# First full version of a two-phase raw-engine kernel: conditioned channel mix, top-2 routing through a DRAM slot table, then grouped expert products with split weights and scatter-add

A Trainium2 kernel in raw Bass, reviewed for correctness before it was run.

## The reference

~~~python
import numpy as np
import jax
import jax.numpy as jnp
def _softmax(x, axis=-1):
    return jax.nn.softmax(x, axis=axis)
def _gelu(x):
    return jax.nn.gelu(x, approximate=True)
def _silu(x):
    return jax.nn.silu(x)
def _sigmoid(x):
    return jax.nn.sigmoid(x)
def _layernorm(x, axis=-1, eps=1e-05):
    m = jnp.mean(x, axis=axis, keepdims=True)
    v = jnp.var(x, axis=axis, keepdims=True)
    return (x - m) / jnp.sqrt(v + eps)
def _scatter_add(tgt, idx, src, axis=0):
    return tgt.at[idx].add(src)
def _segment_sum(src, seg, n):
    return jax.ops.segment_sum(src, seg, n)
kernel_name = 'mk_adaln_ffn_d1_seqx_r4_611d1b'
def setup_inputs(seed: int=0):
    np.random.seed(seed)
    _w = jnp.asarray
    def _rec_inputs():
        import jax
        import jax.numpy as jnp
        _rk = jax.random.key(seed)
        x = -7.109e-05 + 0.9999 * jax.random.normal(jax.random.fold_in(_rk, 1), (64, 64, 1024), jnp.float32)
        _lenS = 64 - jax.random.randint(jax.random.fold_in(_rk, 7), (64,), 0, max(1, 64 // 4) + 1, jnp.int32)
        _lenS2 = 64 - jax.random.randint(jax.random.fold_in(_rk, 8), (64,), 0, max(1, 64 // 4) + 1, jnp.int32)
        itok_B_0_15 = jax.random.randint(jax.random.fold_in(_rk, 11), (64,), 0, 16, jnp.int32)
        return (x, itok_B_0_15)
    x, itok_B_0_15 = _rec_inputs()
    def _L0_cond_setup():
        import jax, jax.numpy as jnp
        import numpy as np
        NUM_CONDITIONS = 16
        IN_CH = 64
        OUT_CH = 64
        B = 64
        T = 1024
        key = jax.random.key(seed)
        k_x, k_w, k_c = jax.random.split(key, 3)
        x = jax.random.normal(k_x, (B, IN_CH, T), dtype=jnp.float32)
        bound = float(np.sqrt(6.0 / IN_CH))
        weights = jax.random.uniform(k_w, (NUM_CONDITIONS, IN_CH, OUT_CH), dtype=jnp.float32, minval=-bound, maxval=bound)
        condition = jax.random.randint(k_c, (B,), 0, NUM_CONDITIONS, dtype=jnp.int64)
        return {'x': x, 'weights': weights, 'condition': condition}
    _L0_cond_all = _L0_cond_setup()
    _L0_cond_in = {k: v for k, v in _L0_cond_all.items() if k in ('weights',)}
    del _L0_cond_all
    def _L0_ffn_setup():
        import jax, jax.numpy as jnp
        import numpy as np
        TOP_K = 2
        key = jax.random.key(seed)
        k0, k1, k2 = jax.random.split(key, 3)
        B, S, D, H, E = (4, 512, 1024, 1024, 8)
        sc = 1.0 / np.sqrt(D).astype(np.float32)
        x = jax.random.normal(k0, (B, S, D), dtype=jnp.float32)
        W_gate = jax.random.normal(k1, (D, E), dtype=jnp.float32) * sc
        b_gate = jnp.zeros((E,), dtype=jnp.float32)
        W_e = jax.random.normal(k2, (E, D, H), dtype=jnp.float32) * sc
        b_e = jnp.zeros((E, H), dtype=jnp.float32)
        return {'x': x, 'W_gate': W_gate, 'b_gate': b_gate, 'W_e': W_e, 'b_e': b_e}
    _L0_ffn_all = _L0_ffn_setup()
    _L0_ffn_in = {k: v for k, v in _L0_ffn_all.items() if k in ('W_gate', 'b_gate', 'W_e', 'b_e')}
    del _L0_ffn_all
    return {'x': x, 'itok_B_0_15': itok_B_0_15, 'L0_cond_weights': _L0_cond_in['weights'], 'L0_ffn_W_gate': _L0_ffn_in['W_gate'], 'L0_ffn_b_gate': _L0_ffn_in['b_gate'], 'L0_ffn_W_e': _L0_ffn_in['W_e'], 'L0_ffn_b_e': _L0_ffn_in['b_e']}
def reference(x, itok_B_0_15, L0_cond_weights, L0_ffn_W_gate, L0_ffn_b_gate, L0_ffn_W_e, L0_ffn_b_e):
    import jax
    import jax.numpy as jnp
    def _L0_cond_ref(x, weights, condition):
        import jax, jax.numpy as jnp
        import numpy as np
        NUM_CONDITIONS = 16
        IN_CH = 64
        OUT_CH = 64
        B = 64
        T = 1024
        W = weights[condition]
        return jnp.einsum('bct,bcd->bdt', x, W)
    def _L0_ffn_ref(x, W_gate, b_gate, W_e, b_e):
        import jax, jax.numpy as jnp
        import numpy as np
        TOP_K = 2
        logits = x @ W_gate + b_gate
        _, top_idx = jax.lax.top_k(logits, TOP_K)
        y_all = jax.nn.relu(jnp.einsum('bsd,edh->bseh', x, W_e) + b_e)
        y = jnp.take_along_axis(y_all, top_idx[..., None], axis=2)
        return y.mean(axis=2)
    x = x + _L0_ffn_ref(_L0_cond_ref(x, L0_cond_weights, itok_B_0_15), L0_ffn_W_gate, L0_ffn_b_gate, L0_ffn_W_e, L0_ffn_b_e)
    return x
_drawn_inputs = setup_inputs
def setup_inputs(seed=0):
    import zlib
    import numpy as np
    out = dict(_drawn_inputs(seed))
    spreads = {'L0_ffn_b_gate': (0.0, 0.1), 'L0_ffn_b_e': (0.0, 0.1)}
    factors = {}
    for name, (base, spread) in spreads.items():
        noise = np.random.default_rng([zlib.crc32(name.encode()), seed]).standard_normal(out[name].shape)
        drawn = base * np.exp(spread * noise) if base else spread * noise
        out[name] = jnp.asarray(drawn.astype(out[name].dtype))
    for name, factor in factors.items():
        out[name] = (out[name] * factor).astype(out[name].dtype)
    return out
~~~

## The kernel

A first version; none has passed the check yet.

The kernel computes the conditioned mix as block-diagonal fp32 matmuls, gates every token in fp32, and places each token's two choices in a per-expert slot table in DRAM, using prefix counts made by matmul. A second phase walks 71 expert-pure tiles of 128 slots: it gathers rows, transposes them, and multiplies by expert weights as three float32r products of hi/lo halves. It then adds the bias, applies a halved ReLU and accumulates into an output that already holds x. Within each phase the ordering between engines is by hand-written semaphores with counts computed from loop registers, so that loads, splits, matmuls and scatters overlap.

~~~python
from contextlib import ExitStack
import numpy as np
import concourse.bass as bass
from concourse import mybir
from concourse.alu_op_type import AluOpType as ALU
P = 128
F32, F32R, BF16 = mybir.dt.float32, mybir.dt.float32r, mybir.dt.bfloat16
I32, U32 = mybir.dt.int32, mybir.dt.uint32
ACTF = mybir.ActivationFunctionType
AX = mybir.AxisListType
BANK = 512
class Chain:
    def __init__(self, eng, sem):
        self.eng, self.sem, self.base, self.n = eng, sem, 0, 0
    def turn(self, base):
        self.base, self.n = base, 0
    def __call__(self, ins):
        self.n += 1
        ins.then_inc(self.sem, 1)
        self.eng.wait_ge(self.sem, self.base + self.n)
def build(nc, x, itok, cond_w, gate_w, gate_b, exp_w, exp_b, out, y_dram, table):
    B, C, D = x.shape
    NCOND = cond_w.shape[0]
    E, _, H = exp_w.shape
    TOK = B * C
    PAIR = P // C
    KD = D // P
    NH = H // BANK
    NTILE = TOK // P
    G = 8
    NG = NTILE // G
    TPE = TOK // P
    NT = 2 * TOK // P + E - 1
    COLS = E * TPE
    ACOLS = COLS + TPE + E
    RAW = 4
    SLOTW = KD * H
    x_rows = x.rearrange("b c t -> (b c) t")
    w_rows = exp_w.rearrange("e (k p) h -> (e k p) h", p=P)
    with ExitStack() as both:
        def sb(ctx, name, shape, dt=F32):
            return ctx.enter_context(nc.sbuf_tensor(name, shape, dt))
        def pb(ctx, name, shape, dt=F32):
            return ctx.enter_context(nc.psum_tensor(name, shape, dt))
        def sem(name):
            return both.enter_context(nc.semaphore(name))
        raw = sb(both, "raw", [P, RAW, H])
        ident = sb(both, "ident", [P, P])
        idx_all = sb(both, "idx_all", [P, ACOLS], U32)
        tile_e = sb(both, "tile_e", [1, NT], I32)
        tile_s = sb(both, "tile_s", [1, NT], I32)
        tile_c = sb(both, "tile_c", [1, NT], I32)
        s_raw = [sem(f"s_raw{i}") for i in range(RAW)]
        s_dve = sem("s_dve")
        s_split = sem("s_split")
        s_sp = sem("s_sp")
        s_step = sem("s_step")
        def load_chunk(sp, row, k):
            sp.dma_start(raw[:, k % RAW, :], w_rows[bass.ds(row, P), :]).then_inc(s_raw[k % RAW], 16)
        with ExitStack() as ph:
            xs = sb(ph, "xs", [P, G, D])
            ys = sb(ph, "ys", [P, G, D])
            yT = sb(ph, "yT", [P, 2, KD, P])
            bd = sb(ph, "bd", [P, G, P])
            cw = sb(ph, "cw", [P, NCOND, C])
            cond = sb(ph, "cond", [1, B], I32)
            wg = sb(ph, "wg", [P, KD, E])
            gb = sb(ph, "gb", [P, E])
            zero = sb(ph, "zero", [P, D])
            spare = sb(ph, "spare", [P, COLS], U32)
            before = sb(ph, "before", [P, P], BF16)
            ones = sb(ph, "ones", [P, P], BF16)
            ones_f = sb(ph, "ones_f", [P, P])
            rev_i = sb(ph, "rev_i", [P, E], I32)
            rev = sb(ph, "rev", [P, E])
            it_i = sb(ph, "it_i", [1, NT], I32)
            it_f = sb(ph, "it_f", [1, NT])
            tok8 = sb(ph, "tok8", [P, G], U32)
            L = sb(ph, "L", [P, G, E])
            L2 = sb(ph, "L2", [P, G, E])
            eq = sb(ph, "eq", [P, G, E])
            top = sb(ph, "top", [P, G])
            w12 = sb(ph, "w12", [P, 2, G])
            oh = sb(ph, "oh", [P, 2, G, E])
            mask = sb(ph, "mask", [P, G, E], BF16)
            seen = sb(ph, "seen", [P, G + 1, E], BF16)
            picked = sb(ph, "picked", [P, 2, G, E])
            rank_f = sb(ph, "rank_f", [P, 2, G])
            rank = sb(ph, "rank", [P, 2, G], I32)
            hi_i = sb(ph, "hi_i", [P, 2, G], I32)
            lo_i = sb(ph, "lo_i", [P, 2, G], I32)
            adr_i = sb(ph, "adr_i", [P, 2, G], I32)
            e12 = sb(ph, "e12", [P, 2, G])
            adr = sb(ph, "adr", [P, 2, G], U32)
            cnt_f = sb(ph, "cnt_f", [1, E])
            cnt_i = sb(ph, "cnt_i", [1, E], I32)
            ntile_i = sb(ph, "ntile_i", [1, E], I32)
            ntile = sb(ph, "ntile", [1, E])
            base = sb(ph, "base", [1, E])
            jump = sb(ph, "jump", [1, E])
            ge = sb(ph, "ge", [1, NT, E - 1])
            gej = sb(ph, "gej", [1, NT, E - 1])
            sums = sb(ph, "sums", [1, 2, NT])
            psY = [pb(ph, f"psY{i}", [P, D]) for i in range(2)]
            psT = pb(ph, "psT", [P, KD, P])
            psG = pb(ph, "psG", [P, BANK])
            psR = pb(ph, "psR", [P, BANK])
            s_xin = [sem(f"s_xin{i}") for i in range(G)]
            s_xout = [sem(f"s_xout{i}") for i in range(G)]
            s_yout = [sem(f"s_yout{i}") for i in range(G)]
            s_par = sem("s_par")
            s_spare = sem("s_spare")
            s_cond = sem("s_cond")
            s_const = sem("s_const")
            s_clr = sem("s_clr")
            s_bd = sem("s_bd")
            s_y = sem("s_y")
            s_yc = sem("s_yc")
            s_t = sem("s_t")
            s_tc = sem("s_tc")
            s_g = sem("s_g")
            s_L = sem("s_L")
            s_mask = sem("s_mask")
            s_rank = sem("s_rank")
            s_adr = sem("s_adr")
            s_sc = sem("s_sc")
            s_scd = sem("s_scd")
            s_tok = sem("s_tok")
            s_cnt = sem("s_cnt")
            s_tab = sem("s_tab")
            with nc.Block() as block:
                @block.sync
                def _(sp):
                    sp.dma_start(cond[:, :], itok).then_inc(s_cond, 16)
                    for i in range(PAIR):
                        sp.dma_start(cw[C * i:C * (i + 1), :, :],
                                     cond_w.rearrange("n c d -> c n d")).then_inc(s_par, 16)
                    def load(row, s):
                        sp.dma_start(xs[:, s, :], x_rows[bass.ds(row, P), :]).then_inc(s_xin[s], 16)
                    for s in range(G):
                        load(s * P, s)
                        if s == 0:
                            sp.dma_start(wg[:, :, :], gate_w.rearrange("(k p) e -> p k e", p=P)).then_inc(s_par, 16)
                            sp.dma_start(gb[:, :], gate_b.partition_broadcast(P)).then_inc(s_par, 16)
                    def turn(g, more):
                        for s in range(G + G // 2):
                            if s < G:
                                sp.wait_ge(s_xin[s], g * 16 + 16)
                                sp.dma_start(out[bass.ds((g * G + s) * P, P), :], xs[:, s, :]).then_inc(s_xout[s], 16)
                            r = s - G // 2
                            if more and r >= 0:
                                sp.wait_ge(s_y, (g * G + r + 1) + G)
                                sp.wait_ge(s_xout[r], g * 16 + 16)
                                sp.sem_inc(s_sp, 1)
                                load(((g + 1) * G + r) * P, r)
                    with sp.Fori(0, NG - 1, 1) as g:
                        turn(g, True)
                    turn(NG - 1, False)
                    for k in range(RAW):
                        load_chunk(sp, k * P, k)
                    for s in range(G):
                        sp.wait_ge(s_xout[s], 16 * NG)
                @block.gpsimd
                def _(pool):
                    own = Chain(pool, s_clr)
                    own(nc.gpsimd.memset(bd[:, :, :], 0.0))
                    own(nc.gpsimd.memset(ident[:, :], 0.0))
                    nc.gpsimd.memset(ones[:, :], 1.0)
                    own(nc.gpsimd.memset(ones_f[:, :], 1.0))
                    nc.gpsimd.iota(tok8[:, :], pattern=[[P, G]], base=0, channel_multiplier=1)
                    nc.gpsimd.affine_select(out=ident[:, :], in_=ident[:, :], compare_op=ALU.not_equal, fill=1.0,
                                            base=0, pattern=[[-1, P]], channel_multiplier=1)
                    own(nc.gpsimd.affine_select(out=before[:, :], in_=ones_f[:, :], compare_op=ALU.is_gt, fill=0.0,
                                                base=0, pattern=[[1, P]], channel_multiplier=-1))
                    nc.gpsimd.iota(rev_i[:, :], pattern=[[-1, E]], base=E, channel_multiplier=0)
                    nc.gpsimd.iota(it_i[:, :], pattern=[[1, NT]], base=0, channel_multiplier=0)
                    nc.gpsimd.iota(spare[:, :], pattern=[[0, COLS]], base=TOK, channel_multiplier=1)
                    nc.gpsimd.iota(idx_all[:, :], pattern=[[0, ACOLS]], base=TOK, channel_multiplier=1)
                    own(nc.gpsimd.memset(zero[:, :], 0.0))
                    pool.sem_inc(s_const, 1)
                    pool.sem_inc(s_scd, 1)
                    pool.dma_start(table.rearrange("(p c) o -> p (c o)", p=P), spare[:, :]).then_inc(s_spare, 16)
                    pool.dma_start(y_dram[TOK:TOK + P, :], zero[:, :]).then_inc(s_spare, 16)
                    pool.dma_start(out[TOK:TOK + P, :], zero[:, :]).then_inc(s_spare, 16)
                    pool.wait_ge(s_cond, 16)
                    pool.wait_ge(s_par, 16 * (PAIR + 2))
                    def diagonals(g, first=False):
                        for s in range(G):
                            if not first:
                                pool.wait_ge(s_y, g * G + s + 1)
                            for i in range(PAIR):
                                c = pool.value_load(cond[0:1, bass.ds((g * G + s) * PAIR + i, 1)],
                                                    min_val=0, max_val=NCOND - 1)
                                rows = slice(C * i, C * (i + 1))
                                last = nc.gpsimd.tensor_copy(bd[rows, s, C * i:C * (i + 1)],
                                                             cw[rows, bass.ds(c, 1), :].rearrange("p o c -> p (o c)"))
                                last.then_inc(s_bd, 1)
                        pool.wait_ge(s_bd, (g + 1) * (G * PAIR))
                    def scatters(g):
                        pool.wait_ge(s_adr, g + 1)
                        pool.sem_inc(s_step, 1)
                        for r in range(2):
                            for s in range(G):
                                pool.indirect_dma_start(
                                    out=table, out_offset=bass.IndirectOffsetOnAxis(ap=adr[:, r, s:s + 1], axis=0),
                                    in_=tok8[:, s:s + 1], in_offset=None).then_inc(s_sc, 16)
                        pool.wait_ge(s_sc, g * (16 * 2 * G) + 16 * 2 * G)
                        pool.sem_inc(s_scd, 1)
                        nc.gpsimd.tensor_scalar(tok8[:, :], tok8[:, :], G * P, None, ALU.add).then_inc(s_tok, 1)
                        pool.wait_ge(s_tok, g + 1)
                    diagonals(0, first=True)
                    pool.wait_ge(s_spare, 48)
                    with pool.Fori(0, NG - 1, 1) as g:
                        diagonals(g + 1)
                        scatters(g)
                    scatters(NG - 1)
                    pool.dma_start(idx_all[:, 0:COLS], table.rearrange("(p c) o -> p (c o)", p=P)).then_inc(s_tab, 16)
                    pool.wait_ge(s_tab, 16)
                @block.tensor
                def _(pe):
                    pe.sem_inc(s_y, G)
                    pe.sem_inc(s_g, 2)
                    pe.wait_ge(s_const, 1)
                    pe.wait_ge(s_par, 16 * (PAIR + 2))
                    def product(g, s):
                        n = g * G + s
                        pe.wait_ge(s_xin[s], g * 16 + 16)
                        pe.wait_ge(s_bd, (n + 1) * PAIR)
                        pe.wait_ge(s_yc, n + 1)
                        for h in range(D // BANK):
                            last = nc.tensor.matmul(psY[s % 2][:, h * BANK:(h + 1) * BANK], bd[:, s, :],
                                                    xs[:, s, h * BANK:(h + 1) * BANK], start=True, stop=True)
                        last.then_inc(s_y, 1)
                    def transposes(g, s):
                        n = g * G + s
                        pe.wait_ge(s_yc, n + 3)
                        pe.wait_ge(s_tc, n + 1)
                        for k in range(KD):
                            last = nc.tensor.transpose(psT[:, k, :], ys[:, s, k * P:(k + 1) * P], ident[:, :])
                        last.then_inc(s_t, 1)
                    def gate(g, s):
                        n = g * G + s
                        if s == 0:
                            pe.wait_ge(s_L, g + 1)
                        pe.wait_ge(s_tc, n + 2)
                        for k in range(KD):
                            last = nc.tensor.matmul(psG[:, s * E:(s + 1) * E], yT[:, s % 2, k, :], wg[:, k, :],
                                                    start=(k == 0), stop=(k == KD - 1))
                        last.then_inc(s_g, 1)
                    with pe.Fori(0, NG, 1) as g:
                        for s in range(G + 2):
                            if s < G:
                                product(g, s)
                            if 1 <= s <= G:
                                transposes(g, s - 1)
                            if s >= 2:
                                gate(g, s - 2)
                        pe.wait_ge(s_mask, g + 1)
                        nc.tensor.matmul(psR[:, 0:G * E], before[:, :], mask[:, :, :].rearrange("p g e -> p (g e)"),
                                         start=True, stop=False)
                        nc.tensor.matmul(psR[:, 0:G * E], ones[:, :],
                                         seen[:, 0:G, :].rearrange("p g e -> p (g e)"),
                                         start=False, stop=True).then_inc(s_rank, 1)
                    nc.tensor.matmul(psG[:, 0:E], ones[:, :], seen[:, G, :], start=True, stop=True).then_inc(s_cnt, 1)
                @block.scalar
                def _(act):
                    act.sem_inc(s_yc, 2)
                    def turn(g, first=False):
                        for s in range(G):
                            n = g * G + s
                            act.wait_ge(s_y, n + 1 + G)
                            if not first:
                                act.wait_ge(s_yout[s], g * 16)
                            nc.scalar.copy(ys[:, s, :], psY[s % 2][:, :]).then_inc(s_yc, 1)
                            act.wait_ge(s_yc, n + 3)
                            act.dma_start(y_dram[bass.ds(n * P, P), :], ys[:, s, :]).then_inc(s_yout[s], 16)
                    turn(0, first=True)
                    with act.Fori(1, NG, 1) as g:
                        turn(g)
                    for s in range(G):
                        act.wait_ge(s_yout[s], 16 * NG)
                @block.vector
                def _(dve):
                    own = Chain(dve, s_dve)
                    V = nc.vector
                    dve.sem_inc(s_tc, 1)
                    dve.sem_inc(s_L, 1)
                    dve.wait_ge(s_const, 1)
                    V.tensor_copy(it_f[:, :], it_i[:, :])
                    V.tensor_copy(rev[:, :], rev_i[:, :])
                    own(V.memset(seen[:, :, :], 0.0))
                    dve.wait_ge(s_par, 16 * (PAIR + 2))
                    def bc(ap, shape):
                        return ap.to_broadcast(shape)
                    STEPS = 32
                    start = own.n
                    GE = [P, G, E]
                    with dve.Fori(0, NG, 1) as g:
                        own.turn(g * STEPS + start)
                        for s in range(G):
                            n = g * G + s
                            dve.wait_ge(s_t, n + 1)
                            dve.wait_ge(s_g, n + 1)
                            V.tensor_copy(yT[:, s % 2, :, :], psT[:, :, :]).then_inc(s_tc, 1)
                        dve.wait_ge(s_g, g * G + G + 2)
                        V.tensor_tensor(L[:, :, :], psG[:, 0:G * E].rearrange("p (g e) -> p g e", e=E),
                                        gb[:, :].unsqueeze(1).to_broadcast(GE), ALU.add).then_inc(s_L, 1)
                        dve.wait_ge(s_L, g + 2)
                        revb = rev[:, :].unsqueeze(1).to_broadcast(GE)
                        src = L
                        for r in range(2):
                            own(V.tensor_reduce(top[:, :], src[:, :, :], AX.X, ALU.max))
                            own(V.tensor_tensor(eq[:, :, :], src[:, :, :],
                                                top[:, :].unsqueeze(2).to_broadcast(GE), ALU.is_ge))
                            own(V.tensor_tensor(eq[:, :, :], eq[:, :, :], revb, ALU.mult))
                            own(V.tensor_reduce(w12[:, r, :], eq[:, :, :], AX.X, ALU.max))
                            own(V.tensor_tensor(oh[:, r, :, :], w12[:, r, :].unsqueeze(2).to_broadcast(GE), revb,
                                                ALU.is_equal))
                            if r == 0:
                                own(V.scalar_tensor_tensor(L2[:, :, :], oh[:, 0, :, :], -3.0e38, L[:, :, :],
                                                           ALU.mult, ALU.add))
                                src = L2
                        own(V.tensor_tensor(mask[:, :, :], oh[:, 0, :, :], oh[:, 1, :, :], ALU.add))
                        own(V.tensor_copy(seen[:, 0, :], seen[:, G, :]))
                        for s in range(G):
                            own(V.tensor_tensor(seen[:, s + 1, :], seen[:, s, :], mask[:, s, :], ALU.add))
                        dve.sem_inc(s_mask, 1)
                        dve.wait_ge(s_rank, g + 1)
                        own(V.tensor_tensor(picked[:, :, :, :], oh[:, :, :, :],
                                            psR[:, 0:G * E].rearrange("p (g e) -> p g e", e=E).unsqueeze(1)
                                            .to_broadcast([P, 2, G, E]), ALU.mult))
                        own(V.tensor_reduce(rank_f[:, :, :], picked[:, :, :, :], AX.X, ALU.add))
                        own(V.tensor_copy(rank[:, :, :], rank_f[:, :, :]))
                        own(V.tensor_scalar(hi_i[:, :, :], rank[:, :, :], 7, None, ALU.logical_shift_right))
                        own(V.tensor_scalar(lo_i[:, :, :], rank[:, :, :], P - 1, None, ALU.bitwise_and))
                        own(V.tensor_scalar(e12[:, :, :], w12[:, :, :], -TPE, E * TPE, ALU.mult, ALU.add))
                        own(V.tensor_tensor(e12[:, :, :], e12[:, :, :], hi_i[:, :, :], ALU.add))
                        dve.wait_ge(s_scd, g + 1)
                        own(V.scalar_tensor_tensor(adr[:, :, :], lo_i[:, :, :], COLS, e12[:, :, :],
                                                   ALU.mult, ALU.add))
                        dve.sem_inc(s_adr, 1)
                        assert own.n <= STEPS, own.n
                        if own.n < STEPS:
                            dve.sem_inc(s_dve, STEPS - own.n)
                    own.turn(NG * STEPS + start)
                    dve.wait_ge(s_cnt, 1)
                    own(V.tensor_scalar(cnt_f[:, :], psG[0:1, 0:E], P - 1, None, ALU.add))
                    own(V.tensor_copy(cnt_i[:, :], cnt_f[:, :]))
                    own(V.tensor_scalar(ntile_i[:, :], cnt_i[:, :], 7, None, ALU.logical_shift_right))
                    V.tensor_copy(ntile[:, :], ntile_i[:, :])
                    own(V.memset(base[:, :], 0.0))
                    for e in range(1, E):
                        own(V.tensor_tensor(base[:, e:e + 1], base[:, e - 1:e], ntile[:, e - 1:e], ALU.add))
                    own(V.tensor_scalar(jump[:, :], ntile[:, :], -1.0, TPE, ALU.mult, ALU.add))
                    SH = [1, NT, E - 1]
                    own(V.tensor_tensor(ge[:, :, :], it_f[:, :].unsqueeze(2).to_broadcast(SH),
                                        base[:, 1:E].unsqueeze(1).to_broadcast(SH), ALU.is_ge))
                    own(V.tensor_tensor(gej[:, :, :], ge[:, :, :], jump[:, 0:E - 1].unsqueeze(1).to_broadcast(SH),
                                        ALU.mult))
                    own(V.tensor_reduce(sums[:, 0, :], ge[:, :, :], AX.X, ALU.add))
                    own(V.tensor_reduce(sums[:, 1, :], gej[:, :, :], AX.X, ALU.add))
                    own(V.tensor_copy(tile_e[:, :], sums[:, 0, :]))
                    own(V.tensor_tensor(tile_c[:, :], sums[:, 1, :], it_f[:, :], ALU.add))
                    own(V.tensor_scalar(tile_s[:, :], sums[:, 0, :], 2.0, E, ALU.add, ALU.min))
        with ExitStack() as ph:
            w_hi = sb(ph, "w_hi", [P, 2 * SLOTW], F32R)
            w_lo = sb(ph, "w_lo", [P, 2 * SLOTW], F32R)
            bias = sb(ph, "bias", [P, 2 * H])
            NY = 2
            yg = sb(ph, "yg", [P, NY, D])
            a_hi = sb(ph, "a_hi", [P, 2, D], F32R)
            a_lo = sb(ph, "a_lo", [P, 2, D], F32R)
            o_sb = sb(ph, "o_sb", [P, 2, H])
            idx_g = sb(ph, "idx_g", [P, 2], U32)
            idx_s = sb(ph, "idx_s", [P, 2], U32)
            psT = [pb(ph, f"psT2{i}", [P, D]) for i in range(2)]
            psO = [pb(ph, f"psO{i}", [P, H]) for i in range(2)]
            s_bias = sem("s_bias")
            s_hi = sem("s_hi")
            s_yg = [sem(f"s_yg{i}") for i in range(2)]
            s_ix = sem("s_ix")
            s_tr = sem("s_tr")
            s_ahi = sem("s_ahi")
            s_alo = sem("s_alo")
            s_mm = sem("s_mm")
            s_bo = sem("s_bo")
            s_out = sem("s_out")
            s_add = sem("s_add")
            with nc.Block() as block:
                @block.sync
                def _(sp):
                    def expert(e, first):
                        for k in range(first, KD):
                            sp.wait_ge(s_split, e * KD + k - RAW + 1)
                            sp.sem_inc(s_sp, 1)
                            load_chunk(sp, e * D + k * P, k)
                        sp.wait_ge(s_split, e * KD + 1)
                        sp.sem_inc(s_sp, 1)
                        sp.dma_start(bias[:, bass.ds((e % 2) * H, H)],
                                     exp_b[bass.ds(e, 1), :].rearrange("o h -> (o h)").partition_broadcast(P)
                                     ).then_inc(s_bias, 16)
                    expert(0, RAW)
                    with sp.Fori(1, E, 1) as e:
                        expert(e, 0)
                @block.gpsimd
                def _(pool):
                    cnt = [0]
                    def gather(t, slot, count):
                        c = pool.value_load(tile_c[0:1, bass.ds(t, 1)], min_val=0, max_val=ACOLS - 1)
                        nc.gpsimd.tensor_copy(idx_g[:, slot:slot + 1], idx_all[:, bass.ds(c, 1)]).then_inc(s_ix, 1)
                        pool.wait_ge(s_ix, count + 1)
                        pool.sem_inc(s_step, 1)
                        pool.indirect_dma_start(
                            out=yg[:, slot, :], out_offset=None, in_=y_dram,
                            in_offset=bass.IndirectOffsetOnAxis(ap=idx_g[:, slot:slot + 1], axis=0)
                        ).then_inc(s_yg[slot], 16)
                    def scatter(t, slot, count, first=False):
                        if not first:
                            pool.wait_ge(s_add, t * 16)
                        c = pool.value_load(tile_c[0:1, bass.ds(t, 1)], min_val=0, max_val=ACOLS - 1)
                        nc.gpsimd.tensor_copy(idx_s[:, slot:slot + 1], idx_all[:, bass.ds(c, 1)]).then_inc(s_ix, 1)
                        pool.wait_ge(s_ix, count + 1)
                        pool.wait_ge(s_out, t + 1)
                        pool.sem_inc(s_step, 1)
                        pool.indirect_dma_start(
                            out=out, out_offset=bass.IndirectOffsetOnAxis(ap=idx_s[:, slot:slot + 1], axis=0),
                            in_=o_sb[:, slot, :], in_offset=None, compute_op=ALU.add).then_inc(s_add, 16)
                    gather(0, 0, 0)
                    gather(1, 1, 1)
                    pool.wait_ge(s_tr, 1)
                    gather(2, 0, 2)
                    scatter(0, 0, 3, first=True)
                    with pool.Fori(0, (NT - 3) // 2, 1) as i:
                        for j in range(2):
                            t = i * 2 + (j + 1)
                            pool.wait_ge(s_tr, t + 1)
                            gather(t + 2, (j + 1) % 2, i * 4 + (2 * j + 4))
                            scatter(t, (j + 1) % 2, i * 4 + (2 * j + 5))
                    for t in range(NT - 2, NT):
                        scatter(t, t % 2, 2 * (NT - 3) + 4 + t - (NT - 2))
                    pool.wait_ge(s_add, 16 * NT)
                def split_to(eng, reg, target, body):
                    with eng.While(lambda: eng.snap(reg) < target):
                        body(eng.snap(reg))
                        eng.reg_add(reg, reg, 1)
                def tiles(eng, parts, finish, ahead, reg, split):
                    parts(0, 0)
                    first = eng.value_load(tile_e[0:1, 0:1], min_val=0, max_val=E - 1)
                    split_to(eng, reg, eng.snap(first + 1), split)
                    ahead(0)
                    for v in (1, 2):
                        parts(v, v % 2)
                        finish(v - 1, (v - 1) % 2, True)
                        ahead(v)
                    with eng.Fori(0, (NT - 3) // 2, 1) as i:
                        for j in range(2):
                            v = i * 2 + (3 + j)
                            parts(v, (1 + j) % 2)
                            finish(i * 2 + (2 + j), j, False)
                            ahead(v)
                    finish(NT - 1, (NT - 1) % 2, False)
                @block.tensor
                def _(pe):
                    pe.sem_inc(s_mm, 2)
                    def transposes(t, s):
                        pe.wait_ge(s_yg[s], (t // 2) * 16 + 16)
                        pe.wait_ge(s_alo, t + 1)
                        for k in range(KD):
                            last = nc.tensor.transpose(psT[s][:, k * P:(k + 1) * P], yg[:, s, k * P:(k + 1) * P],
                                                       ident[:, :])
                        last.then_inc(s_tr, 1)
                    def products(t, s):
                        e = pe.value_load(tile_e[0:1, bass.ds(t, 1)], min_val=0, max_val=E - 1)
                        slot = pe.snap((e % 2) * SLOTW)
                        pe.wait_ge(s_alo, t + 3)
                        pe.wait_ge(s_split, (e + 1) * KD)
                        pe.wait_ge(s_bo, t + 1)
                        for k in range(KD):
                            for a, ws in ((a_hi, (w_hi, w_lo)), (a_lo, (w_hi,))):
                                for w in ws:
                                    for h in range(NH):
                                        last = nc.tensor.matmul(
                                            psO[s][:, h * BANK:(h + 1) * BANK], a[:, s, k * P:(k + 1) * P],
                                            w[:, bass.ds(slot + (k * H + h * BANK), BANK)],
                                            start=(k == 0 and a is a_hi and w is w_hi),
                                            stop=(k == KD - 1 and a is a_lo))
                        last.then_inc(s_mm, 1)
                    transposes(0, 0)
                    with pe.Fori(0, (NT - 1) // 2, 1) as i:
                        for j in range(2):
                            t = i * 2 + j
                            transposes(t + 1, (j + 1) % 2)
                            products(t, j)
                    products(NT - 1, 0)
                @block.scalar
                def _(act):
                    reg = act.alloc_register("split_a")
                    act.reg_mov(reg, 0)
                    def split(x):
                        slot = act.snap((x % 2) * SLOTW)
                        for k in range(KD):
                            act.wait_ge(s_raw[k % RAW], x * (16 * KD // RAW) + 16 * (k // RAW + 1))
                            nc.scalar.copy(w_hi[:, bass.ds(slot + k * H, H)], raw[:, k % RAW, :]).then_inc(s_hi, 1)
                    def parts(t, s):
                        act.wait_ge(s_tr, t + 1)
                        act.wait_ge(s_mm, t + 1)
                        nc.scalar.copy(a_hi[:, s, :], psT[s][:, :]).then_inc(s_ahi, 1)
                    def finish(t, s, first):
                        act.wait_ge(s_bo, t + 3)
                        nc.scalar.activation(o_sb[:, s, :], o_sb[:, s, :], ACTF.Relu, scale=0.5).then_inc(s_out, 1)
                    def ahead(t):
                        split_to(act, reg, act.value_load(tile_s[0:1, bass.ds(t, 1)], min_val=0, max_val=E), split)
                    tiles(act, parts, finish, ahead, reg, split)
                @block.vector
                def _(dve):
                    reg = dve.alloc_register("split_v")
                    dve.reg_mov(reg, 0)
                    dve.sem_inc(s_alo, 2)
                    dve.sem_inc(s_bo, 2)
                    def split(x):
                        slot = dve.snap((x % 2) * SLOTW)
                        for k in range(KD):
                            dve.wait_ge(s_raw[k % RAW], x * (16 * KD // RAW) + 16 * (k // RAW + 1))
                            dve.wait_ge(s_hi, x * KD + k + 1)
                            nc.vector.tensor_tensor(w_lo[:, bass.ds(slot + k * H, H)], raw[:, k % RAW, :],
                                                    w_hi[:, bass.ds(slot + k * H, H)],
                                                    ALU.subtract).then_inc(s_split, 1)
                        dve.wait_ge(s_bias, x * 16 + 16)
                    def parts(t, s):
                        dve.wait_ge(s_ahi, t + 1)
                        dve.wait_ge(s_mm, t + 1)
                        nc.vector.tensor_tensor(a_lo[:, s, :], psT[s][:, :], a_hi[:, s, :],
                                                ALU.subtract).then_inc(s_alo, 1)
                    def finish(t, s, first):
                        e = dve.value_load(tile_e[0:1, bass.ds(t, 1)], min_val=0, max_val=E - 1)
                        dve.wait_ge(s_mm, t + 3)
                        if not first:
                            dve.wait_ge(s_add, (t - 1) * 16)
                        nc.vector.tensor_tensor(o_sb[:, s, :], psO[s][:, :], bias[:, bass.ds((e % 2) * H, H)],
                                                ALU.add).then_inc(s_bo, 1)
                    def ahead(t):
                        split_to(dve, reg, dve.value_load(tile_s[0:1, bass.ds(t, 1)], min_val=0, max_val=E), split)
                    tiles(dve, parts, finish, ahead, reg, split)
_INS = ["x", "itok_B_0_15", "L0_cond_weights", "L0_ffn_W_gate", "L0_ffn_b_gate", "L0_ffn_W_e", "L0_ffn_b_e"]
def kernel(**inputs):
    import numpy as _np
    import concourse.bacc as _bacc
    from concourse import mybir as _mybir
    from concourse.bass_utils import run_bass_kernel_spmd as _run
    nc = _bacc.Bacc("TRN2", target_bir_lowering=False, num_devices=1)
    arrays, aps = {}, []
    for name in _INS:
        a = _np.ascontiguousarray(inputs[name])
        if name == "itok_B_0_15":
            a = a.reshape(1, -1)
        arrays[f"in_{name}"] = a
        aps.append(nc.dram_tensor(f"in_{name}", a.shape, _mybir.dt.from_np(a.dtype), kind="ExternalInput").ap())
    batches, channels, features = arrays["in_x"].shape
    experts = arrays["in_L0_ffn_W_e"].shape[0]
    tokens = batches * channels
    out = nc.dram_tensor("out", (tokens + P, features), F32, kind="ExternalOutput").ap()
    y_dram = nc.dram_tensor("y_rows", (tokens + P, features), F32).ap()
    table = nc.dram_tensor("slot_table", (experts * tokens, 1), U32).ap()
    build(nc, *aps, out, y_dram, table)
    r = _run(nc, [arrays], core_ids=[0])
    return r.results[0]["out"][:tokens].reshape(batches, channels, features)
~~~

## The check

The check is the build for the chip, then a run in the instruction-level simulator with its race detector on. The run must end, and the outputs must be finite and agree with the reference within bounds. The ways it can end:

A. it passes
B. a data race: two accesses to the same memory (SBUF, PSUM or DRAM) that nothing orders, a PSUM bank conflict among them
C. a semaphore race: a wait that different increments can meet, or an increment or clear that is not ordered with a wait and can change what the wait sees
D. deadlock or hang: instructions wait on each other for ever, whether the build finds the cycle, the simulator stops, or the run times out
E. NaN or inf turns up in an output or on the way
F. wrong values: finite, but they differ from the reference by more than the check allows
G. a read of memory that was never written or still holds another tile's data, or an access out of bounds
H. the build refuses the kernel: no space, an operand or instruction that the hardware rules do not allow, or a check of the builder such as low-precision accumulation
I. the chip stops the program with an error

## The review, before the run

Sizes: TOK=4096, NTILE=32, G=8, NG=4, COLS=256, ACOLS=296, NT=71, KD=8, RAW=4.

**Space.** Phase 1 uses 2+2+2+1+1 = 8 PSUM banks and phase 2 uses 4×2 = 8. Phase 2 SBUF is about 187 KiB per partition, within the roughly 208 KiB usable. Safe.

**Phase 1 buffers**
- `xs`: the reload waits for `s_y >= (g*G+r+1)+G` (product done) and `s_xout[r]` (store done). `s_y` starts at 8 and product n leaves it at n+9, so the counts match.
- `psY`: product n waits for `s_yc >= n+1`. The start value is 2 and copy n-2 leaves n+1. Safe.
- `ys`: the ACT overwrite waits for `s_yout[s] >= g*16`. Product n also follows the previous group's transposes in PE order. Safe.
- `psT` and `yT`: `s_tc` starts at 1 and `s_g` at 2; waits n+1 and n+1 name copy n-1 and gate n-2. Safe.
- `psG`: gate 0 waits for `s_L >= g+1`. The eight groups in the bank run one after another. The Trainium skill's PSUM page says a first matmul clears bits and not data, so earlier columns survive.
- `mask`, `seen`, `psR`: ordered by `s_mask` and `s_rank`.
- DVE chain: 11+1+1+8+8 = 29 steps, and `sem_inc(s_dve, STEPS - own.n)` adds 3. The next base, (g+1)*32+1, is right.
- Unchained instructions, such as the copy into `ntile`, are followed by a chained one on the same engine.

**Routing.** `before[p,j]=1` for j>p gives an exclusive rank. `seen` reaches at most 32, exact in bf16. `adr = lo*256 + e*32 + hi` is at most 32767. Tie-breaking through `rev` takes the lowest index. Padded tiles reach column 262 at most, inside `idx_all`, and hold distinct spare rows TOK+p. The tile total is at most 71, and `tile_s` always reaches 8, so SP's loop over experts ends.

**Phase 2**
- `raw`: SP waits for `e*KD + k - RAW + 1`, the DVE split of the chunk four earlier. That split waited on ACT through `s_hi`. Each `s_raw` gets 32 per expert, as waited.
- `w_hi`/`w_lo`: the slot for expert x is rewritten in `ahead(t)`, after `finish(t-1)` has seen `products(t-1)` through `s_mm` or `s_bo`. A skipped expert also works, because `ahead(t)` precedes `finish(t)`.
- `bias`: the DMA waits for `s_split >= e*KD+1`, which follows every `finish` of expert e-2.
- `yg`, `idx_g`: reused after `s_tr >= t+1`, which implies the old gather landed.
- `o_sb`, `idx_s`: `s_add >= (t-1)*16` and `t*16` cover scatter t-2 and t-1. Scatter-adds are fully serial, so a token's two additions cannot overlap.
- `s_ix`: 4 + 4*34 = 140, equal to `2*(NT-3)+4`.
- `psT`, `psO`: ACT and DVE reads of one bank are ordered by `s_ahi`; PE writes the other pair.
- Cycles: the gather of t+2 precedes the scatter of t, and PE transposes t+1 before product t. Bias and chunk waits are met by work already issued. No cycle found.

**Numerics.** fp32 gating leaves little chance of a flipped choice among 4096 tokens. Three hi/lo products keep the expert matmul close to fp32. The mask -3e38 stays finite. ReLU with `scale=0.5` gives the mean of two.

**Least trusted place.** `scatters` issues 16 indirect writes to `table` with only one wait, `s_sc >= g*256+256`, at the end. The Trainium skill's DMA page says DMAs in flight are not ordered with each other. The 2048 addresses of a group are distinct because ranks per expert are unique, so no bytes overlap. A detector that charges each scatter with the whole of `table` would still object.

Second come builder rules: register-held offsets in matmul operands, `(t // 2)` and `e % 2` on loop values, and mixed int32/fp32 operands. Shift and mask steps keep int32 on both sides, and each vector instruction has at most one PSUM input.

Chances: A 0.43, B 0.18, C 0.08, D 0.06, E 0.02, F 0.07, G 0.03, H 0.11, I 0.02.

Forecast: A

## The result

The version passed the check.

## Why

The run shows that the build, the race detector and the value check all accepted this version. The reasons below come from the code. No run with a part left out is shown, so every slip named here is not run.

**Slot table.** One group issues 16 indirect writes of 128 addresses into `table`, with one wait at the end, `pool.wait_ge(s_sc, g * (16 * 2 * G) + 16 * 2 * G)`. It asks for the full 256 per group, so no partial count is used. The 2048 addresses differ because ranks per expert are unique: `before` counts lower partitions of the same tile, and `seen[:, 0:G, :]` counts earlier tiles. Had `before` kept its diagonal, every rank would be one too high. Slot 0 of each expert would stay spare, and any of experts 0 to 6 whose count is a non-zero multiple of 128 would lose its last token; expert 7's next column is still walked by a trailing tile. Earlier fills of `table` are ordered by `pool.wait_ge(s_spare, 48)`.

**Scatter-add.** A token sits in two tiles, one per chosen expert, so two adds hit the same `out` row. `pool.wait_ge(s_add, t * 16)` makes them serial. Inside one DMA the indices are unique: a tile holds one expert, a token picks an expert once, and padding goes to row TOK+p. The initial x rows landed before phase 2 through `sp.wait_ge(s_xout[s], 16 * NG)`, which is a wait on SP alone and so relies on the end of the first block joining the engines. Without the `s_add` wait, two adds could be in flight on one row and `idx_s` could change under a running scatter.

**Weight and bias slots.** `ahead(t)` may refill the slot of the expert that tile t-1 used. On DVE, `finish(t-1)` first waits for `s_mm >= t+2`, and product t-1 leaves exactly t+2 from a start of 2. On ACT, `act.wait_ge(s_bo, t + 3)`, called with t-1, gives the same point. For the bias of expert e from 2 on, the chain is: `finish` raises `s_bo`, ACT waits for it before its copies, the copies raise `s_hi`, DVE's split waits for `s_hi`, and SP waits for `s_split`. Calling `ahead(v)` before `finish(v - 1, ...)` would break this and could also overwrite weights in use.

**Increments without data.** `dve.sem_inc(s_mask, 1)` and `dve.sem_inc(s_adr, 1)` are not attached to an instruction. They are sound because each `own(...)` before them already waited for completion. The chain uses 29 steps and tops up 3, so the base `g*32+1` holds on all four trips.

**Loop ends.** There are at most 64+7 = 71 tiles. Tile 70 always has `tile_e` 7, so `tile_s` reaches 8 and all eight experts are split. If the last expert could go unsplit, SP would wait on `s_split` for ever.

**Finite values.** Padded slots read `y_dram[TOK:TOK + P]`, which `zero` filled. Without that store the gather would read rows never written. Padded columns end at 262, below 296.

The evidence does not settle whether the detector compares exact addresses or was satisfied in another way with the 16 unordered writes. Nor does it show the margin of the value check, or any routing pattern beyond the inputs run. An expert with no tokens is argued only from code.

## On a chip

Nothing shown ran on a chip. The table scatters write 4-byte elements, 16 DMAs unordered, and the Trainium skill's page "DMA: Bandwidth & Descriptors" says transfers below 512 B are read-modify-write; it does not say whether distinct neighbouring words in flight are safe, so that point is open. How float32r rounds on the chip, and so the accuracy of the hi/lo products, is not settled by anything shown.

## The review in hindsight

The forecast was right. The deciding step was to take each semaphore with its start value and compare the count left by the producer with the count the consumer waits for, together with the finding that "The 2048 addresses of a group are distinct because ranks per expert are unique". That showed that no bytes overlap in the place it trusted least.

Three points were thinner than they should be. The bias line says the wait "follows every `finish` of expert e-2" without giving the chain through `s_bo`, `s_hi` and `s_split`; the conclusion holds, but a reader cannot check it from that sentence. The scatter-add was cleared for order between DMAs, yet the review never argues that real tokens are unique within one DMA. It also says nothing of the hand-over between the phases, where `out` must already hold x and `y_dram` its rows; the waits on `s_xout` and `s_yout` at the end of the first block settle it, provided that the end of a block joins the engines.

## What to carry to other kernels

For hand-written semaphores, write down the start value, the count each producer leaves and the count each consumer needs, then test the first and last trip and any loop whose length depends on data. For indirect scatters, prove separately that indices are unique within one transfer and that overlapping transfers are ordered; accumulating writes need both. When an increment stands alone on a sequencer and is to signal earlier work of its engine, look for a completion wait or an explicit drain before it. When a refill is cleared by another engine's progress, name every link of the chain.
